# A change to a kernel

A Trainium2 kernel in raw Bass. Each change is traced through the code before it is run; then its result is given, and at the end why.

## The inputs

From the reference program:

~~~python
kernel_name = 'mk_recurrent_d2_jaxref_r8_99eb28'
~~~

The reference program's inputs, by name, type and shape:

~~~text
L0_attn_x: float32 [1, 2048, 128]
L0_attn_w_qkv: float32 [128, 384]
L0_attn_w_out: float32 [128, 128]
L0_attn_b_out: float32 [128]
L0_attn_gamma: float32 [128]
L0_attn_beta: float32 [128]
L0_ffn_attention_mask: float32 [4, 1, 512, 512]
L0_ffn_position_ids: int32 [4, 512]
L0_ffn_router_w: float32 [128, 1]
L0_ffn_router_b: float32 [1]
L0_ffn_wq: float32 [128, 128]
L0_ffn_wk: float32 [128, 128]
L0_ffn_wv: float32 [128, 128]
L0_ffn_wo: float32 [128, 128]
L0_ffn_w1: float32 [128, 512]
L0_ffn_w2: float32 [512, 128]
L0_ffn_ln1: float32 [128]
L0_ffn_ln2: float32 [128]
L1_attn_W_Q: float32 [16, 128, 64]
L1_attn_W_K: float32 [16, 128, 64]
L1_attn_W_V: float32 [16, 128, 64]
L1_attn_W_O: float32 [16, 64, 128]
L1_attn_b_Q: float32 [16, 64]
L1_attn_b_K: float32 [16, 64]
L1_attn_b_V: float32 [16, 64]
L1_attn_b_O: float32 [128]
L1_ffn_w_gate: int32 [384, 128]
L1_ffn_w_up: int32 [384, 128]
L1_ffn_w_down: int32 [128, 384]
~~~

## The kernel

This version passes the check below. Parts that the changes do not touch are left out, as marked.

~~~python
from contextlib import ExitStack
import math
import numpy as np
import concourse.bass as bass
from concourse import mybir
F32 = mybir.dt.float32
F32R = mybir.dt.float32r
BF16 = mybir.dt.bfloat16
I32 = mybir.dt.int32
ALU = mybir.AluOpType
ACT = mybir.ActivationFunctionType
AX_X = mybir.AxisListType.X
P = 128
S = 2048
D = 128
T = S // P
C = 512
NC = S // C
TC = C // P
H = 16
HD0 = D // H
PARTS = 3
ROWS0 = PARTS * PARTS * HD0
GH = 4
G = H // GH
LN_EPS = 1e-5
KERN_EPS = 1e-6
RMS_EPS = 1e-6
SEL = S // 8 - 1
SLOTS = SEL + 1
NS = SLOTS // P
SELS = [P, SEL - P]
MP = 512
MT = MP // P
F0 = 512
FT = F0 // P
# ... lines 37 to 39 left out
Q_SCALE = 1.0 / 127.0
NEG = -1e30
EXP_MAX = 80.0
class Chain:
    def __init__(self, engine, semaphore):
        self.engine, self.semaphore, self.steps = engine, semaphore, 0
    def __call__(self, instruction):
        instruction.then_inc(self.semaphore, 1)
        self.steps += 1
        self.engine.wait_ge(self.semaphore, self.steps)
def rsqrt_refine(link, nc, out, root, square, work):
    link(nc.vector.reciprocal(out, root))
    link(nc.vector.tensor_tensor(work, out, out, ALU.mult))
    link(nc.vector.tensor_tensor(work, work, square, ALU.mult))
    link(nc.vector.tensor_scalar(work, work, -0.5, 1.5, ALU.mult, ALU.add))
    link(nc.vector.tensor_tensor(out, out, work, ALU.mult))
class Shared:
    pass
def prepare(nc, a, sh):
    with ExitStack() as ctx:
        def sb(name, shape, dt=F32):
            return ctx.enter_context(nc.sbuf_tensor(name, shape, dt))
        def sem(name):
            return ctx.enter_context(nc.semaphore(name))
# ... lines 64 to 97 left out
        def _(sp):
            for c in range(NC):
                sp.dma_start(sh.x[:, c * TC:(c + 1) * TC, :], x_view[:, c * TC:(c + 1) * TC, :])\
                    .then_inc(x_loaded[c], 16)
            sp.dma_start(wqkv[:, :], a["L0_attn_w_qkv"]).then_inc(w_loaded, 16)
            for m in range(2):
                for n in range(PARTS):
                    last = [part1_done, part2_done, part3_done][n]
                    sp.wait_ge(last, NC * (m + 1))
                    sp.dma_start(sh.parts_dram[m, n], parts[:, m, n, :]).then_inc(parts_stored, 16)
            sp.wait_ge(parts_stored, 16 * 2 * PARTS)
        @block.gpsimd
        def _(pool):
            nc.gpsimd.memset(sh.ident[:, :], 0.0).then_inc(ident_zero, 1)
            nc.gpsimd.memset(sh.ones[:, :], 1.0).then_inc(cs_done, 1)
            pool.wait_ge(ident_zero, 1)
            nc.gpsimd.affine_select(out=sh.ident[:, :], in_=sh.ident[:, :], compare_op=ALU.not_equal, fill=1.0,
                                    base=0, pattern=[[-1, P]], channel_multiplier=1).then_inc(ident_done, 1)
            pool.wait_ge(w_loaded, 16)
            for m in range(3):
                nc.gpsimd.tensor_copy(w_parts[:, m, :].rearrange("d (h j) -> d h j", j=HD0),
                                      wqkv[:, :].rearrange("d (h c j) -> d c h j", c=3, j=HD0)[:, m])\
                    .then_inc(w_parted, 1)
        @block.vector
        def _(dve):
# ... lines 123 to 137 left out
            for n in range(2 * NC):
                m, c = n // NC, n % NC
                at = slice(c * C, (c + 1) * C)
                dve.wait_ge(part1_done, n + 1)
                if n >= 2:
                    dve.wait_ge(part3_done, n - 1)
                nc.vector.tensor_tensor(rest[:, n % 2, 0, :], bank[4 + n % 2], parts[:, m, 0, at],
                                        ALU.subtract).then_inc(rest1_done, 1)
                dve.wait_ge(part2_done, n + 1)
                nc.vector.tensor_tensor(parts[:, m, 2, at], rest[:, n % 2, 0, :], parts[:, m, 1, at],
                                        ALU.subtract).then_inc(part3_done, 1)
            for c in range(NC):
# ... lines 150 to 153 left out
        def _(act):
            act.wait_ge(var_done, 1)
            nc.scalar.activation(root[:, :], var_eps[:, :], ACT.Sqrt).then_inc(root_done, 1)
            for c in range(NC):
                act.wait_ge(turned, c + 1)
                nc.scalar.copy(sh.xnT[:, c * C:(c + 1) * C], bank[c]).then_inc(turned_out, 1)
            for n in range(2 * NC):
                m, c = n // NC, n % NC
                at = slice(c * C, (c + 1) * C)
                act.wait_ge(projected, n + 1)
                nc.scalar.copy(parts[:, m, 0, at], bank[4 + n % 2]).then_inc(part1_done, 1)
                act.wait_ge(rest1_done, n + 1)
                nc.scalar.copy(parts[:, m, 1, at], rest[:, n % 2, 0, :]).then_inc(part2_done, 1)
        @block.tensor
        def _(pe):
# ... lines 169 to 191 left out
def attention0(nc, a, sh):
    with ExitStack() as ctx:
        def sb(name, shape, dt=F32):
            return ctx.enter_context(nc.sbuf_tensor(name, shape, dt))
        def sem(name):
            return ctx.enter_context(nc.semaphore(name))
        VW = 32
        WR = 4
        NB = 2
        LOADS = 2 * PARTS * PARTS
        ACT_HEADS = (0, 1)
        DVE_HEADS = (2, 3)
# ... lines 204 to 227 left out
        def _(sp):
            for group in range(G):
                par = group % NB
                if group >= NB:
                    sp.wait_ge(weighted, WR + (group - NB + 1) * NC * T)
                heads = slice(group * GH * HD0, (group + 1) * GH * HD0)
                for n in range(PARTS):
                    for r in range(PARTS):
# ... lines 236 to 260 left out
            def scores(par, done, kt, qc):
                for h in range(GH):
                    if h in ACT_HEADS:
                        pe.wait_ge(act_relu, (done + kt) * len(ACT_HEADS) + ACT_HEADS.index(h) + 1)
                    else:
                        pe.wait_ge(dve_relu, (done + kt) * len(DVE_HEADS) + DVE_HEADS.index(h) + 1)
                    nc.tensor.matmul(score_bank[h], k_rows[par][0:ROWS0, h, kt * P:(kt + 1) * P],
                                     q_rows[par][0:ROWS0, h, bass.ds(qc * C, C)],
                                     start=True, stop=True).then_inc(scored, 1)
            def weigh(par, done, kt):
                pe.wait_ge(act_relu, (done + kt + 2) * len(ACT_HEADS))
                pe.wait_ge(dve_relu, (done + kt + 2) * len(DVE_HEADS))
                for h in range(GH):
                    last = nc.tensor.matmul(out_bank[h * VW:(h + 1) * VW, :], v_cols[par][:, kt, h, :],
                                            w[:, kt % WR, h, :], start=(kt == 0), stop=(kt == T - 1))
                last.then_inc(weighted, 1)
# ... lines 277 to 297 left out
        def _(act):
            with act.Fori(0, G * NC) as turn:
                for kt in range(T):
                    act.wait_ge(weighted, turn * T + (kt + 1))
                    for h in ACT_HEADS:
                        act.wait_ge(scored, turn * (T * GH) + (kt * GH + h + 1))
                        nc.scalar.activation(w[:, kt % WR, h, :], score_bank[h], ACT.Relu).then_inc(act_relu, 1)
# ... lines 305 to 327 left out
def routed0(nc, a, sh):
    with ExitStack() as ctx:
        def sb(name, shape, dt=F32):
            return ctx.enter_context(nc.sbuf_tensor(name, shape, dt))
        def sem(name):
            return ctx.enter_context(nc.semaphore(name))
        TWO_PI = (6.28125, 0.0019350051879882812, 3.019916050561733e-07)
        ROUND = 1.5 * 2.0 ** 23
        HALF = HD0 // 2
        INV_FREQ = [float(f) for f in np.float32(1.0) / np.float32(10000.0) ** (
            np.arange(0, HD0, 2, dtype=np.float32) / np.float32(HD0))]
        GELU_C = 2.0 * math.sqrt(2.0 / math.pi)
# ... lines 340 to 476 left out
        def _(dve):
# ... lines 478 to 572 left out
            def mask_scores(h):
                dve.wait_ge(scored, h + 1)
                for s in range(NS):
                    last = nc.vector.tensor_tensor_reduce(
                        out=prob[:, h, s, :], in0=bank[h % 2][:, s * SLOTS:s * SLOTS + SEL],
                        in1=mask_sel[:, s, 0:SEL], scale=1.0, scalar=-3.0e38, op0=ALU.add, op1=ALU.max,
                        accum_out=top[:, h, s:s + 1])
                link(last)
                nc.vector.tensor_scalar(top[:, h, :], top[:, h, :], -1.0, None, ALU.mult).then_inc(masked, 1)
            def take_probs(h):
                dve.wait_ge(prob_turned, h + 1)
                if h >= 4:
                    dve.wait_ge(weighted, h - 3)
                nc.vector.tensor_copy(probT[:, h % 4, :, :], bank[2 + h % 2].rearrange("p (k q) -> p k q", k=NS))\
                    .then_inc(probT_done, 1)
# ... lines 588 to 630 left out
            for c in range(NC):
                at = slice(c * TC, (c + 1) * TC)
                dve.wait_ge(sig_exp, c + 1)
                link(nc.vector.tensor_scalar(sig[:, at, :], sig[:, at, :], 1.0, None, ALU.add))
                link(nc.vector.reciprocal(sig[:, at, :], sig[:, at, :]))
                link(nc.vector.tensor_tensor(sh.g[:, at, :], sh.g[:, at, :], sig[:, at, :], ALU.mult))
        @block.scalar
        def _(act):
            for n in range(NS * NC):
                s, c = n // NC, n % NC
                act.wait_ge(placed, n + 1)
                nc.scalar.copy(onehotT[:, s, c * C:(c + 1) * C], bank[c]).then_inc(placed_out, 1)
            for n in range(2):
                act.wait_ge(cols_taken, n + 1)
                nc.scalar.copy(mask_cols[:, 2 * n:2 * n + 2, :], bank[n].rearrange("p (c s) -> p c s", c=2))\
                    .then_inc(cols_out, 1)
            act.wait_ge(square_ready, 1)
# ... lines 648 to 699 left out
            def rows(r):
                return row_last[:, :] if r == MT - 1 else onehot[:, r, :]
# ... lines 702 to 715 left out
            def turn_hn(n, turn_bank):
                for s in range(NS):
                    pe.wait_ge(hn_done, n * NS + s + 1)
                    last = nc.tensor.transpose(turn_bank[:, s * P:(s + 1) * P], hn[:, s, :], sh.ident[:, :])
                last.then_inc(hn_turned, 1)
                pe.wait_ge(hnT_done, n + 1)
# ... lines 722 to 732 left out
            def score(h):
                pe.wait_ge(qkT_done, h + 1)
                if h >= 2:
                    pe.wait_ge(masked, h - 1)
                for s in range(NS):
                    last = nc.tensor.matmul(bank[h % 2][:, s * SLOTS:s * SLOTS + SEL], qT[:, h, s * P:(s + 1) * P],
                                            kT[:, 0:SEL], start=True, stop=True)
                last.then_inc(scored, 1)
            def turn_probs(h):
                pe.wait_ge(exped, h + 1)
                if h >= 2:
                    pe.wait_ge(probT_done, h - 1)
                for k in range(NS):
                    for s in range(NS):
                        last = nc.tensor.transpose(bank[2 + h % 2][0:SELS[k], k * SLOTS + s * P:k * SLOTS + (s + 1) * P],
                                                   prob[:, h, s, k * P:k * P + SELS[k]], sh.ident[:, :])
                last.then_inc(prob_turned, 1)
            def weigh(h):
                pe.wait_ge(probT_done, h + 1)
                for s in range(NS):
                    for k in range(NS):
                        last = nc.tensor.matmul(bank[4][:, s * D + h * HD0:s * D + (h + 1) * HD0],
                                                probT[0:SELS[k], h % 4, k, s * P:(s + 1) * P],
                                                vs[0:SELS[k], k, h * HD0:(h + 1) * HD0],
                                                start=(k == 0), stop=(k == NS - 1))
                last.then_inc(weighted, 1)
# ... lines 759 to 795 left out
def join0(nc, a, sh):
    with ExitStack() as ctx:
        def sb(name, shape, dt=F32):
            return ctx.enter_context(nc.sbuf_tensor(name, shape, dt))
        def sem(name):
            return ctx.enter_context(nc.semaphore(name))
# ... lines 802 to 824 left out
        def _(sp):
            sp.dma_start(w_out[:, :], a["L0_attn_w_out"]).then_inc(w_loaded, 16)
            for n, name in enumerate(("b_out", "gamma", "beta")):
                sp.dma_start(rows[:, n, :], a["L0_attn_" + name].partition_broadcast(P)).then_inc(w_loaded, 16)
# ... lines 829 to 850 left out
        def _(act):
            for c in range(NC):
                act.wait_ge(turned, c + 1)
                nc.scalar.copy(oT[:, c * C:(c + 1) * C], bank[c]).then_inc(oT_done, 1)
            for n in range(2):
                act.wait_ge(var_done, n + 1)
                nc.scalar.activation(root[:, n, :], var_eps[:, n, :], ACT.Sqrt).then_inc(root_done, 1)
            for c in range(NC):
                act.wait_ge(xn_turned, c + 1)
                nc.scalar.copy(sh.xnT[:, c * C:(c + 1) * C], bank[c]).then_inc(xnT_done, 1)
        @block.vector
        def _(dve):
            link = Chain(dve, step)
            def moments_of(n, src):
                for t in range(T):
                    last = nc.vector.bn_stats(stats[:, t, :], src[:, t, :])
                link(last)
                for t in range(T):
                    last = nc.vector.bn_aggr(moments[:, t, :], stats[:, t, :])
                link(last)
                nc.vector.tensor_scalar(var_eps[:, n, :], moments[:, :, 1], LN_EPS, None, ALU.add)\
                    .then_inc(var_done, 1)
                dve.wait_ge(root_done, n + 1)
                rsqrt_refine(link, nc, rstd[:, n, :], root[:, n, :], var_eps[:, n, :], newton[:, :])
            def row(n):
                return rows[:, n:n + 1, :].to_broadcast([P, T, D])
            dve.wait_ge(w_loaded, 64)
            for c in range(NC):
                at = slice(c * TC, (c + 1) * TC)
                dve.wait_ge(projected, c + 1)
                last = nc.vector.tensor_tensor(y[:, at, :], bank[4 + c].rearrange("p (t d) -> p t d", d=D),
                                               sh.xa[:, at, 0:D], ALU.add)
            link(last)
            link(nc.vector.tensor_tensor(y[:, :, :], y[:, :, :], row(0), ALU.add))
# ... lines 885 to 897 left out
def gated1(nc, a, sh):
    with ExitStack() as ctx:
        def sb(name, shape, dt=F32):
            return ctx.enter_context(nc.sbuf_tensor(name, shape, dt))
        def sem(name):
            return ctx.enter_context(nc.semaphore(name))
        w_int = sb("w_int", [P, 3, F1], I32)
        w_real = sb("w_real", [P, 3, F1])
        wT = sb("wT", [P, 3, F1])
        act_gate = sb("act_gate", [P, 2, C])
        inner = sb("inner", [P, F1T, S])
        w_loaded = sem("w1_loaded")
        w_scaled = sem("w1_scaled")
        w_turned = sem("w1_turned")
        wT_done = sem("w1T_done")
        gate_done = sem("gate1_done")
        gate_act = sem("gate1_act")
        inner_done = sem("inner1_done")
        down_done = sem("down1_done")
        g_done = sem("g1_done")
        bank = sh.bank
        block = ctx.enter_context(nc.Block())
        @block.sync
        def _(sp):
            for n, name in enumerate(("w_gate", "w_up")):
                sp.dma_start(w_int[:, n, :].rearrange("p (t d) -> p t d", d=D),
                             a["L1_ffn_" + name].rearrange("(t p) d -> p t d", p=P)).then_inc(w_loaded, 16)
            sp.dma_start(w_int[:, 2, :], a["L1_ffn_w_down"]).then_inc(w_loaded, 16)
        @block.tensor
        def _(pe):
            for n in range(3):
                pe.wait_ge(w_scaled, n + 1)
                for f in range(F1T):
                    last = nc.tensor.transpose(bank[n][:, f * P:(f + 1) * P], w_real[:, n, f * P:(f + 1) * P],
                                               sh.ident[:, :])
                last.then_inc(w_turned, 1)
            pe.wait_ge(wT_done, 3)
            for f in range(F1T):
                for c in range(NC):
                    n = f * NC + c
                    if n >= 2:
                        pe.wait_ge(inner_done, n - 1)
                    for m in range(2):
                        last = nc.tensor.matmul(bank[2 * (n % 2) + m], wT[:, m, f * P:(f + 1) * P],
                                                sh.xnT[:, c * C:(c + 1) * C], start=True, stop=True)
                    last.then_inc(gate_done, 1)
            pe.wait_ge(inner_done, F1T * NC)
            for c in range(NC):
                for j in range(TC):
                    t = c * TC + j
                    for f in range(F1T):
                        last = nc.tensor.matmul(bank[4 + c][:, j * P:(j + 1) * P], inner[:, f, t * P:(t + 1) * P],
                                                wT[:, 2, f * P:(f + 1) * P], start=(f == 0), stop=(f == F1T - 1))
                last.then_inc(down_done, 1)
        @block.scalar
        def _(act):
            for n in range(3):
                act.wait_ge(w_turned, n + 1)
                nc.scalar.copy(wT[:, n, :], bank[n][:, 0:F1]).then_inc(wT_done, 1)
            for n in range(F1T * NC):
                act.wait_ge(gate_done, n + 1)
                if n >= 2:
                    act.wait_ge(inner_done, n - 1)
                nc.scalar.activation(act_gate[:, n % 2, :], bank[2 * (n % 2)], ACT.Silu).then_inc(gate_act, 1)
            for c in range(NC):
                act.wait_ge(down_done, c + 1)
                nc.scalar.activation(sh.g[:, c * TC:(c + 1) * TC, :], bank[4 + c].rearrange("p (t d) -> p t d", d=D),
                                     ACT.Silu).then_inc(g_done, 1)
        @block.vector
        def _(dve):
            dve.wait_ge(w_loaded, 48)
            for n in range(3):
                nc.vector.tensor_scalar(w_real[:, n, :], w_int[:, n, :], Q_SCALE, None, ALU.mult).then_inc(w_scaled, 1)
            for n in range(F1T * NC):
                f, c = n // NC, n % NC
                dve.wait_ge(gate_act, n + 1)
                nc.vector.tensor_tensor(inner[:, f, c * C:(c + 1) * C], act_gate[:, n % 2, :], bank[2 * (n % 2) + 1],
                                        ALU.mult).then_inc(inner_done, 1)
def one(ap, n, axis):
    if isinstance(n, int):
        return ap[n] if axis == 0 else ap[:, n]
    if axis == 0:
        return ap[bass.ds(n, 1)].rearrange("o m d -> (o m) d")
    if len(ap.shape) == 3:
        return ap[:, bass.ds(n, 1), :].rearrange("p o m -> p (o m)")
    return ap[:, bass.ds(n, 1), :, :].rearrange("p o t d -> p (o t) d")
def column(bias, m, h, part):
    return bias[part, m, h:h + 1] if isinstance(h, int) else bias[part, m, bass.ds(h, 1)]
def attention1(nc, a, sh, out):
    with ExitStack() as ctx:
        def sb(name, shape, dt=F32):
            return ctx.enter_context(nc.sbuf_tensor(name, shape, dt))
        def sem(name):
            return ctx.enter_context(nc.semaphore(name))
        W = HD1
        TOP, LOW = slice(0, W), slice(W, 2 * W)
        PR = 4
        LEAD = 2
        SCALE = 1.0 / math.sqrt(HD1)
        PAIRS = [(qc, j) for qc in range(NC) for j in range(2 * qc + 2)]
        NPAIR = len(PAIRS)
        BODY = 2
        maxima = [[("maximum", (i, c)) for i in range(qc * TC, (qc + 1) * TC) for c in range(qc + 1)]
                  for qc in range(NC)]
        UNIT = [("project", 0), ("project", 1)] + maxima[0]
        for qc in range(1, NC):
            UNIT += [("project", qc + 1)] if qc + 1 < NC else []
            UNIT += maxima[qc][:5] + [("turn", qc - 1)] + maxima[qc][5:]
        UNIT += [("turn", NC - 1)]
        UNITS = len(UNIT)
        PROJECT = [UNIT.index(("project", c)) for c in range(NC)]
        TURN = [UNIT.index(("turn", c)) for c in range(NC)]
        GAPS = 4
        HOLD = {"project": 4, "maximum": 2, "turn": 3}
        READY = 8
        SPREAD = (NPAIR - 2) * GAPS
        slot_units = [[] for _ in range(NPAIR * GAPS)]
        BANK, free, ready = [], [0, 0], {}
        for u, (kind, what) in enumerate(UNIT):
            after = {"project": 0, "maximum": ready.get(("project", what[0] // TC)) if kind == "maximum" else 0,
                     "turn": ready.get(("chunk", what))}[kind]
            b = 0 if free[0] <= free[1] else 1
            slot = min(max(u * SPREAD // UNITS, free[b], after, 0), NPAIR * GAPS - 1)
            BANK.append(b)
            slot_units[slot].append(u)
            free[b] = slot + HOLD[kind]
            if kind == "project":
                ready[kind, what] = slot + READY
            elif kind == "maximum":
                ready["chunk", what[0] // TC] = slot + HOLD[kind] + 2
        FREED = [BANK[:u + 1].count(BANK[u]) for u in range(UNITS)]
        BANK_FREES = [BANK.count(b) for b in range(2)]
        CHUNK_END = [(qc + 1) * (qc + 2) - 1 for qc in range(NC)]
        MIX_STEP = [min(n + 1, NPAIR - 1) for n in CHUNK_END]
        SUM_STEP = [min(n + 2, NPAIR - 1) for n in CHUNK_END]
        wkq = [sb(f"wkq{n}", [P, 2 * W]) for n in range(2)]
        wo = sb("wo", [P, H, D])
        bias = sb("bias", [P, H])
        row_o = sb("row_o", [P, D])
        q_hi = [sb(f"q_hi{n}", [P, S], F32R) for n in range(2)]
        k_both = [sb(f"k_both{n}", [P, S], F32R) for n in range(2)]
        q_lo = [sb(f"q_lo{n}", [P, S], F32R) for n in range(2)]
        k_hi = [sb(f"k_hi{n}", [P, S], F32R) for n in range(2)]
        causal = sb("causal", [P, P], BF16)
        never = sb("never", [P, P], BF16)
        ident_b = sb("ident_b", [P, P], BF16)
        v_all = sb("v_all", [P, H, T, W])
        v_head = [sb(f"v_head{n}", [P, T, W]) for n in range(2)]
        prob = sb("prob1", [P, PR, 2, C])
        acc = sb("acc", [P, 2, C])
        z = sb("z", [P, C])
        part_max = sb("part_max", [P, T, NC])
        neg_max = sb("neg_max", [P, T])
        inv = sb("inv", [P, TC])
        attn = sh.xa[:, :, 0:D]
        rows = prob[:, 0, :, :].rearrange("p m c -> p (m c)")
        bias_rows = acc[0:H, 0, 0:2 * W]
        wv = v_head[0][:, :, :].rearrange("p t d -> p (t d)")
        bias_loaded = sem("bias_loaded")
        wv_loaded = sem("wv_loaded")
        rows_loaded1 = sem("rows_loaded1")
        wo_loaded = sem("wo_loaded")
        qk_loaded = [sem(f"qk_loaded{n}") for n in range(2)]
        v_loaded = [sem(f"v_loaded{n}") for n in range(2)]
        consts_set = sem("consts1_set")
        pool_step = sem("pool1_step")
        bias_turned = sem("bias_turned")
        bias_done = sem("bias_done")
        v_projected = sem("v1_projected")
        v_done = sem("v1_done")
        prep_filled = sem("prep_filled")
        prep_freed = [sem(f"prep_freed{b}") for b in range(2)]
        act_split = sem("act_split")
        doubled = sem("doubled")
        max_done = sem("max_done")
        part_step = sem("part_step")
        st_filled = sem("st_filled")
        exp_done = sem("exp_done")
        weighted = sem("weighted1")
        summed = sem("summed")
        z_copied = sem("z_copied")
        mixed = sem("mixed1")
        inv_done = sem("inv_done")
        sum_done = sem("sum_done")
        added = sem("added")
        result_step = sem("result_step")
        act_passed = sem("act_passed")
        result_done = sem("result_done")
        stored = sem("stored")
        bank = sh.bank
        st_slot = [sh.psum[:, 2 * n:2 * n + 2, :] for n in range(2)]
        v_bank = bank[0:4]
        prep_bank = bank[4:6]
        sum_bank = prep_bank[0]
        out_bank = bank[6]
        mix_bank = bank[7]
        block = ctx.enter_context(nc.Block())
        def first_column(qc, j, m=0):
            return max(0, (2 * j + m) * P - qc * C)
        def wait_freed(engine, h, u):
            engine.wait_ge(prep_freed[BANK[u]], h * BANK_FREES[BANK[u]] + FREED[u])
        def heads(engine, body):
            with engine.Fori(0, H // BODY - 1) as n:
                for p in range(BODY):
                    body(engine.snap(n * BODY + p), p, True)
            for p in range(BODY):
                body(H - BODY + p, p, p < BODY - 1)
        def ahead(h, p, n, more):
            if n + LEAD < NPAIR:
                return [(h, p, n + LEAD)]
            return [(h + 1, 1 - p, n + LEAD - NPAIR)] if more else []
        @block.sync
        def _(sp):
            for m, name in enumerate(("b_K", "b_Q")):
                sp.dma_start(bias_rows[:, m * W:(m + 1) * W], a["L1_attn_" + name]).then_inc(bias_loaded, 16)
            sp.dma_start(wv.rearrange("m (h d) -> m h d", d=W), a["L1_attn_W_V"].rearrange("h m d -> m h d"))\
                .then_inc(wv_loaded, 16)
            def load_qk(h, p):
                for n, name in enumerate(("W_K", "W_Q")):
                    sp.dma_start(wkq[p][:, n * W:(n + 1) * W], one(a["L1_attn_" + name], h, 0))\
                        .then_inc(qk_loaded[p], 16)
            def load_v(h, p):
                sp.dma_start(v_head[p][:, :, :], one(v_all, h, 1)).then_inc(v_loaded[p], 16)
            load_qk(0, 0)
            sp.dma_start(rows[:, :], a["L1_attn_b_V"].rearrange("h d -> (h d)").partition_broadcast(P))\
                .then_inc(rows_loaded1, 16)
            sp.dma_start(row_o[:, :], a["L1_attn_b_O"].partition_broadcast(P)).then_inc(rows_loaded1, 16)
            load_qk(1, 1)
            for n in range(2):
                sp.dma_start(wo[n * W:(n + 1) * W, :, :], a["L1_attn_W_O"].rearrange("h d m -> d h m"))\
                    .then_inc(wo_loaded, 16)
            sp.wait_ge(v_done, 2 * T)
            for h in range(2):
                load_v(h, h)
            with sp.Fori(0, H // BODY - 1) as n:
                for p in range(BODY):
                    h = sp.snap(n * BODY + p)
                    sp.wait_ge(prep_filled, h * UNITS + (PROJECT[-1] + 1))
                    load_qk(h + 2, p)
                    sp.wait_ge(weighted, (h + 1) * NPAIR + PR)
                    load_v(h + 2, p)
            for c in range(NC):
                sp.wait_ge(result_done, c + 1)
                sp.dma_start(out[0].rearrange("(t p) d -> p t d", p=P)[:, c * TC:(c + 1) * TC, :],
                             attn[:, c * TC:(c + 1) * TC, :]).then_inc(stored, 16)
            sp.wait_ge(stored, 16 * NC)
        @block.gpsimd
        def _(pool):
            pool.sem_inc(exp_done, 2)
            pool.sem_inc(weighted, PR)
            pool.sem_inc(summed, PR)
            pool.sem_inc(sum_done, 2)
            pool.sem_inc(mixed, 1)
            pool.sem_inc(inv_done, 1)
            pool.sem_inc(z_copied, 1)
            pool.sem_inc(added, 1)
            link = Chain(pool, pool_step)
            link(nc.gpsimd.memset(causal[:, :], 0.0))
            link(nc.gpsimd.affine_select(out=causal[:, :], in_=causal[:, :], compare_op=ALU.is_ge, fill=NEG,
                                         base=0, pattern=[[-1, P]], channel_multiplier=1))
            link(nc.gpsimd.memset(never[:, :], NEG))
            link(nc.gpsimd.tensor_copy(ident_b[:, :], sh.ident[:, :]))
            for n in range(2):
                last = nc.gpsimd.memset(k_hi[n][W:W + 1, :].bitcast(F32), 1.0)
            last.then_inc(consts_set, 1)
            def body(h, p, more):
                for n, (qc, j) in enumerate(PAIRS):
                    pool.wait_ge(exp_done, h * NPAIR + (n + 3))
                    pair = prob[:, n % PR, :, :]
                    sums = acc[:, qc % 2, :]
                    if j == 0:
                        pool.wait_ge(sum_done, h * NC + (qc + 1))
                        nc.gpsimd.tensor_tensor(sums, pair[:, 0, :], pair[:, 1, :], ALU.add).then_inc(summed, 1)
                    else:
                        q0, q1 = first_column(qc, j), first_column(qc, j, 1)
                        pool.wait_ge(summed, h * NPAIR + (n + PR))
                        nc.gpsimd.tensor_tensor(sums[:, q0:C], sums[:, q0:C], pair[:, 0, q0:C], ALU.add)\
                            .then_inc(part_step, 1)
                        pool.wait_ge(part_step, h * (NPAIR - NC) + (n - qc))
                        nc.gpsimd.tensor_tensor(sums[:, q1:C], sums[:, q1:C], pair[:, 1, q1:C], ALU.add)\
                            .then_inc(summed, 1)
            heads(pool, body)
        @block.tensor
        def _(pe):
            pe.wait_ge(bias_loaded, 32)
            nc.tensor.transpose(mix_bank[:, 0:H], bias_rows, sh.ident[0:H, 0:H]).then_inc(bias_turned, 1)
            def project_v(u):
                t, n = u // 2, u % 2
                if u >= len(v_bank):
                    pe.wait_ge(v_done, u - len(v_bank) + 1)
                nc.tensor.matmul(v_bank[u % len(v_bank)], sh.xnT[:, t * P:(t + 1) * P], wv[:, n * C:(n + 1) * C],
                                 start=True, stop=True).then_inc(v_projected, 1)
            def prepare_unit(h, p, u, sums=None):
                kind, what = UNIT[u]
                to = prep_bank[BANK[u]]
                before = FREED[u] - 1
                if before or not (isinstance(h, int) and h == 0):
                    pe.wait_ge(prep_freed[BANK[u]], h * BANK_FREES[BANK[u]] + before)
                if sums is not None:
                    pe.wait_ge(inv_done, sums)
                if kind == "project":
                    last = nc.tensor.matmul(to, wkq[p][:, :], sh.xnT[:, what * C:(what + 1) * C],
                                            start=True, stop=True)
                elif kind == "maximum":
                    i, c = what
                    if c == 0 and i % TC == 0:
                        wait_freed(pe, h, PROJECT[i // TC])
                        pe.wait_ge(doubled, h * NC + (i // TC + 1))
                    n = min(C, (i + 1) * P - c * C)
                    diagonal = c == i // TC
                    last = nc.tensor.matmul(to[:, 0:n], q_hi[p][:, i * P:(i + 1) * P], k_both[p][:, c * C:c * C + n],
                                            start=True, stop=not diagonal)
                    if diagonal:
                        last = nc.tensor.matmul(to[:, n - P:n], ident_b[:, :], causal[:, :], start=False, stop=True)
                else:
                    pe.wait_ge(max_done, h * NC + (what + 1))
                    for j in range(TC):
                        t = what * TC + j
                        last = nc.tensor.transpose(to[0:1, j * P:(j + 1) * P], neg_max[:, t:t + 1], sh.ident[:, :])
                last.then_inc(prep_filled, 1)
            def score_half(h, p, n, m):
                qc, j = PAIRS[n]
                if m == 0:
                    pe.wait_ge(exp_done, h * NPAIR + (n + 1))
                    if j == 0:
                        wait_freed(pe, h, TURN[qc])
                q0 = first_column(qc, j, m)
                at = slice(qc * C + q0, (qc + 1) * C)
                kt = slice((2 * j + m) * P, (2 * j + m + 1) * P)
                bank_m = st_slot[n % 2][:, m, :]
                diagonal = j >= 2 * qc
                if diagonal and m == 1:
                    nc.tensor.matmul(bank_m[:, q0 - P:q0], ident_b[:, :], never[:, :], start=True, stop=True)
                nc.tensor.matmul(bank_m[:, q0:C], k_both[p][:, kt], q_hi[p][:, at], start=True, stop=False)
                last = nc.tensor.matmul(bank_m[:, q0:C], k_hi[p][0:W + 1, kt], q_lo[p][0:W + 1, at],
                                        start=False, stop=not diagonal)
                if diagonal:
                    last = nc.tensor.matmul(bank_m[:, q0:q0 + P], causal[:, :], ident_b[:, :], start=False, stop=True)
                if m == 1:
                    last.then_inc(st_filled, 1)
            def weigh(h, p, n):
                qc, j = PAIRS[n]
                pe.wait_ge(exp_done, h * NPAIR + (n + 3))
                if j == 0:
                    pe.wait_ge(z_copied, h * NC + (qc + 1))
                for m in range(2):
                    q0 = 0 if j == 0 else first_column(qc, j, m)
                    last = nc.tensor.matmul(out_bank[m * W:(m + 1) * W, q0:C], v_head[p][:, 2 * j + m, :],
                                            prob[:, n % PR, m, q0:C], start=(j == 0), stop=(j == 2 * qc + 1))
                last.then_inc(weighted, 1)
            def mix(h, qc):
                turn = h * NC + qc
                pe.wait_ge(z_copied, turn + 2)
                pe.wait_ge(added, turn + 1)
                for j in range(TC):
                    last = nc.tensor.matmul(mix_bank[:, j * P:(j + 1) * P], z[:, j * P:(j + 1) * P], one(wo, h, 1),
                                            start=True, stop=True)
                last.then_inc(mixed, 1)
            def take_sums(h, qc, before):
                pe.wait_ge(prep_freed[0], before)
                pe.wait_ge(inv_done, h * NC + (qc + 1))
                pe.wait_ge(summed, h * NPAIR + (CHUNK_END[qc] + 1 + PR))
                for j in range(TC):
                    last = nc.tensor.matmul(sum_bank[:, j:j + 1], acc[:, qc % 2, j * P:(j + 1) * P], sh.ones[:, 0:1],
                                            start=True, stop=True)
                last.then_inc(sum_done, 1)
            pe.wait_ge(wv_loaded, 16)
            pe.wait_ge(rows_loaded1, 32)
            pe.wait_ge(consts_set, 1)
            pe.wait_ge(bias_done, 1)
            pe.wait_ge(qk_loaded[0], 32)
            for s in range(NPAIR * GAPS):
                if s % 2 == 0 and s < 4 * T:
                    project_v(s // 2)
                for u in slot_units[s]:
                    prepare_unit(0, 0, u)
            pe.wait_ge(v_done, 2 * T)
            pe.wait_ge(wo_loaded, 32)
            for n in range(LEAD):
                for m in range(2):
                    score_half(0, 0, n, m)
            def body(h, p, more):
                pe.wait_ge(v_loaded[p], (h + (2 - p)) * 8)
                if more:
                    pe.wait_ge(qk_loaded[1 - p], (h + (p + 2)) * 16)
                freed = 0
                sums = h * NC + 1
                for n, (qc, j) in enumerate(PAIRS):
                    for gap in range(GAPS):
                        if gap == 1:
                            weigh(h, p, n)
                        if gap >= 2:
                            for args in ahead(h, p, n, more):
                                score_half(*args, gap - 2)
                        if more:
                            for u in slot_units[n * GAPS + gap]:
                                if BANK[u] == 0:
                                    prepare_unit(h + 1, 1 - p, u, sums)
                                    freed, sums = FREED[u], None
                                else:
                                    prepare_unit(h + 1, 1 - p, u)
                    if n in MIX_STEP:
                        mix(h, MIX_STEP.index(n))
                    if n in SUM_STEP:
                        take_sums(h, SUM_STEP.index(n), (h + 1) * BANK_FREES[0] + freed)
                        sums = h * NC + (SUM_STEP.index(n) + 2)
            heads(pe, body)
        @block.scalar
        def _(act):
            act.wait_ge(bias_turned, 1)
            nc.scalar.copy(bias[:, :], mix_bank[:, 0:H]).then_inc(bias_done, 1)
            act.wait_ge(bias_done, 1)
            def prepare_unit(h, p, u):
                kind, what = UNIT[u]
                src = prep_bank[BANK[u]]
                if kind != "maximum":
                    at = slice(what * C, (what + 1) * C)
                    act.wait_ge(prep_filled, h * UNITS + (u + 1))
                    act.sem_inc(act_passed, 1)
                if kind == "project":
                    bias_k = bias[TOP, h:h + 1] if isinstance(h, int) else bias[TOP, bass.ds(h, 1)]
                    bias_q = bias[LOW, h:h + 1] if isinstance(h, int) else bias[LOW, bass.ds(h, 1)]
                    nc.scalar.activation(k_both[p][TOP, at], src[TOP, :], ACT.Identity, bias=bias_k)\
                        .then_inc(act_split, 1)
                    nc.scalar.activation(q_hi[p][LOW, at], src[LOW, :], ACT.Identity, bias=bias_q)\
                        .then_inc(act_split, 1)
                    act.wait_ge(act_split, (h * NC + (what + 1)) * 2)
                    nc.scalar.copy(k_hi[p][TOP, at], k_both[p][TOP, at])
                    nc.scalar.copy(q_hi[p][TOP, at], q_hi[p][LOW, at]).then_inc(doubled, 1)
                elif kind == "turn":
                    nc.scalar.copy(q_lo[p][W:W + 1, at], src[0:1, :]).then_inc(prep_freed[BANK[u]], 1)
            def exponentials(h, n):
                qc, j = PAIRS[n]
                q0 = first_column(qc, j)
                act.wait_ge(st_filled, h * NPAIR + (n + 1))
                act.wait_ge(weighted, h * NPAIR + (n + 1))
                act.wait_ge(summed, h * NPAIR + (n + 1))
                nc.scalar.activation(prob[:, n % PR, :, q0:C], st_slot[n % 2][:, :, q0:C], ACT.Exp, scale=SCALE)\
                    .then_inc(exp_done, 1)
            for s in range(NPAIR * GAPS):
                for u in slot_units[s]:
                    prepare_unit(0, 0, u)
            for n in range(LEAD):
                exponentials(0, n)
            def body(h, p, more):
                for n in range(NPAIR):
                    for gap in range(GAPS):
                        if more:
                            for u in slot_units[n * GAPS + gap]:
                                prepare_unit(h + 1, 1 - p, u)
                    for head, _, pair in ahead(h, p, n, more):
                        exponentials(head, pair)
            heads(act, body)
        @block.vector
        def _(dve):
            link = Chain(dve, result_step)
            dve.wait_ge(rows_loaded1, 32)
            link(nc.vector.tensor_copy(attn[:, :, :], row_o[:, :].unsqueeze(1).to_broadcast([P, T, D])))
            dve.wait_ge(bias_done, 1)
            def bias_v(u):
                t, n = u // 2, u % 2
                half = slice(n * H // 2, (n + 1) * H // 2)
                dve.wait_ge(v_projected, u + 1)
                nc.vector.tensor_tensor(v_all[:, half, t, :], v_bank[u % len(v_bank)].rearrange("p (h d) -> p h d", d=W),
                                        rows[:, n * C:(n + 1) * C].rearrange("p (h d) -> p h d", d=W), ALU.add)\
                    .then_inc(v_done, 1)
            def prepare_unit(h, p, u):
                kind, what = UNIT[u]
                src = prep_bank[BANK[u]]
                if kind == "project":
                    at = slice(what * C, (what + 1) * C)
                    bias_k = bias[TOP, h:h + 1] if isinstance(h, int) else bias[TOP, bass.ds(h, 1)]
                    bias_q = bias[LOW, h:h + 1] if isinstance(h, int) else bias[LOW, bass.ds(h, 1)]
                    dve.wait_ge(act_split, (h * NC + what) * 2 + 1)
                    nc.vector.scalar_tensor_tensor(out=k_both[p][LOW, at], in0=src[TOP, :], scalar=bias_k,
                                                   in1=k_both[p][TOP, at].bitcast(F32),
                                                   op0=ALU.add, op1=ALU.subtract)
                    dve.wait_ge(act_split, (h * NC + (what + 1)) * 2)
                    nc.vector.scalar_tensor_tensor(out=q_lo[p][TOP, at], in0=src[LOW, :], scalar=bias_q,
                                                   in1=q_hi[p][LOW, at].bitcast(F32),
                                                   op0=ALU.add, op1=ALU.subtract)\
                        .then_inc(prep_freed[BANK[u]], 1)
                elif kind == "maximum":
                    i, c = what
                    n = min(C, (i + 1) * P - c * C)
                    dve.wait_ge(prep_filled, h * UNITS + (u + 1))
                    nc.vector.tensor_reduce(part_max[:, i, c:c + 1], src[:, 0:n], AX_X, ALU.max)\
                        .then_inc(prep_freed[BANK[u]], 1)
                    if (i + 1) % TC == 0 and c == i // TC:
                        for b in range(2):
                            wait_freed(dve, h, max(v for v in range(u + 1) if BANK[v] == b and UNIT[v][0] == "maximum"))
                        if not (isinstance(h, int) and h == 0):
                            dve.wait_ge(prep_filled, (h - 1) * UNITS + (TURN[c] + 1))
                        tiles = slice(c * TC, (c + 1) * TC)
                        nc.vector.tensor_reduce(neg_max[:, tiles], part_max[:, tiles, 0:c + 1], AX_X, ALU.max,
                                                negate=True).then_inc(max_done, 1)
            def copy_out(h, qc):
                turn = h * NC + qc
                dve.wait_ge(weighted, h * NPAIR + (CHUNK_END[qc] + 1 + PR))
                dve.wait_ge(mixed, turn + 1)
                nc.vector.tensor_copy(z[:, :], out_bank).then_inc(z_copied, 1)
            def add(h, qc):
                turn = h * NC + qc
                dve.wait_ge(sum_done, turn + 3)
                nc.vector.reciprocal(inv[:, :], sum_bank[:, 0:TC]).then_inc(inv_done, 1)
                dve.wait_ge(inv_done, turn + 2)
                dve.wait_ge(mixed, turn + 2)
                for j in range(TC):
                    t = qc * TC + j
                    last = nc.vector.scalar_tensor_tensor(out=attn[:, t, :], in0=mix_bank[:, j * P:(j + 1) * P],
                                                          scalar=inv[:, j:j + 1], in1=attn[:, t, :],
                                                          op0=ALU.mult, op1=ALU.add)
                last.then_inc(added, 1)
            def finish(qc):
                at = slice(qc * TC, (qc + 1) * TC)
                dve.wait_ge(added, (H - 1) * NC + (qc + 2))
                link(nc.vector.tensor_tensor(attn[:, at, :], attn[:, at, :], sh.g[:, at, :], ALU.mult))
                nc.vector.tensor_tensor(attn[:, at, :], attn[:, at, :], sh.x[:, at, :], ALU.add)\
                    .then_inc(result_done, 1)
            for s in range(NPAIR * GAPS):
                if s % 2 == 0 and s < 4 * T:
                    bias_v(s // 2)
                for u in slot_units[s]:
                    prepare_unit(0, 0, u)
            def body(h, p, more):
                for n in range(NPAIR):
                    for gap in range(GAPS):
                        if gap == 1 and n in CHUNK_END:
                            copy_out(h, CHUNK_END.index(n))
                        if more:
                            for u in slot_units[n * GAPS + gap]:
                                prepare_unit(h + 1, 1 - p, u)
                    if n in SUM_STEP:
                        add(h, SUM_STEP.index(n))
                        if isinstance(h, int) and h == H - 1:
                            finish(SUM_STEP.index(n))
            heads(dve, body)
INPUTS = [
    "L0_attn_x", "L0_attn_w_qkv", "L0_attn_w_out", "L0_attn_b_out", "L0_attn_gamma", "L0_attn_beta",
    "L0_ffn_attention_mask", "L0_ffn_position_ids", "L0_ffn_router_w", "L0_ffn_router_b", "L0_ffn_wq", "L0_ffn_wk",
    "L0_ffn_wv", "L0_ffn_wo", "L0_ffn_w1", "L0_ffn_w2", "L0_ffn_ln1", "L0_ffn_ln2",
    "L1_attn_W_Q", "L1_attn_W_K", "L1_attn_W_V", "L1_attn_W_O", "L1_attn_b_Q", "L1_attn_b_K", "L1_attn_b_V",
    "L1_attn_b_O", "L1_ffn_w_gate", "L1_ffn_w_up", "L1_ffn_w_down",
]
def build(nc, a, out):
    with ExitStack() as ctx:
        sh = Shared()
        def sb(name, shape, dt=F32):
            return ctx.enter_context(nc.sbuf_tensor(name, shape, dt))
# ... lines 1447 to 1452 left out
        sh.psum = ctx.enter_context(nc.psum_tensor("psum", [P, 8, C], F32))
        sh.bank = [sh.psum[:, b, :] for b in range(8)]
        sh.parts_dram = nc.dram_tensor("parts_dram", [2, PARTS, D, S], BF16, kind="Internal").ap()
        with ExitStack() as layer0:
            sh.v0 = layer0.enter_context(nc.sbuf_tensor("v0", [P, T, D], F32))
            sh.o0 = layer0.enter_context(nc.sbuf_tensor("o0", [P, T, H, HD0], F32))
# ... lines 1459 to 1464 left out
def kernel(**inputs):
# ... lines 1466 to 1469 left out
    for name in INPUTS:
        array = np.ascontiguousarray(inputs[name])
        arrays["in_" + name] = array
        a[name] = nc.dram_tensor("in_" + name, array.shape, mybir.dt.from_np(array.dtype), kind="ExternalInput").ap()
    out = nc.dram_tensor("out", (1, S, D), F32, kind="ExternalOutput").ap()
# ... lines 1475 to 1478 left out
~~~

## The check

Each version is built for the chip and then run in the instruction-level simulator with its race detector on. The run must end, and the outputs must be finite and agree with the reference within bounds. A version can fail by a data race, a semaphore race, a deadlock, NaN or inf, wrong values, a read of memory that it has not written, or a refusal by the build. The simulator fills memory that was never written with NaN and refuses most reads of bytes that still belong to an earlier tile. The race detector takes semaphore waits and drains, with what follows from them, as order. Queue order serves between TensorE's matmuls and transposes, except in the row-tile case below; on another engine it does not order a compute instruction's write after an earlier compute instruction's read, whatever the distance. It also counts as data races, when nothing orders them, two engines on one PSUM bank and 32-partition quadrant, reads included; two matmuls from different row tiles of one tiling mode into one bank and quadrant; and two Pool instructions in which different Q7 cores both read or both write the same 16 partitions, the cores being counted from each operand's start partition. A wait on an engine's compute instruction covers its earlier compute instructions. Most reads of SBUF or PSUM bytes last written under another tensor's name are refused, padding included.

## Change 1, to the kernel above

~~~diff
--- before.py
+++ after.py
@@ -1009,7 +1009,7 @@
         TURN = [UNIT.index(("turn", c)) for c in range(NC)]
         GAPS = 4
         HOLD = {"project": 4, "maximum": 2, "turn": 3}
-        READY = 8
+        READY = 12
         SPREAD = (NPAIR - 2) * GAPS
         slot_units = [[] for _ in range(NPAIR * GAPS)]
         BANK, free, ready = [], [0, 0], {}
@@ -1118,6 +1118,12 @@
                         .then_inc(qk_loaded[p], 16)
             def load_v(h, p):
                 sp.dma_start(v_head[p][:, :, :], one(v_all, h, 1)).then_inc(v_loaded[p], 16)
+            def double_high(h, p, c):
+                at = slice(c * C, (c + 1) * C)
+                sp.wait_ge(act_split, (h * NC + c) * 2 + 1)
+                sp.dma_start(k_hi[p][TOP, at].bitcast(F32), k_both[p][TOP, at].bitcast(F32)).then_inc(doubled, 16)
+                sp.wait_ge(act_split, (h * NC + c) * 2 + 2)
+                sp.dma_start(q_hi[p][TOP, at].bitcast(F32), q_hi[p][LOW, at].bitcast(F32)).then_inc(doubled, 16)
             load_qk(0, 0)
             sp.dma_start(rows[:, :], a["L1_attn_b_V"].rearrange("h d -> (h d)").partition_broadcast(P))\
                 .then_inc(rows_loaded1, 16)
@@ -1126,6 +1132,8 @@
             for n in range(2):
                 sp.dma_start(wo[n * W:(n + 1) * W, :, :], a["L1_attn_W_O"].rearrange("h d m -> d h m"))\
                     .then_inc(wo_loaded, 16)
+            for c in range(NC):
+                double_high(0, 0, c)
             sp.wait_ge(v_done, 2 * T)
             for h in range(2):
                 load_v(h, h)
@@ -1134,8 +1142,12 @@
                     h = sp.snap(n * BODY + p)
                     sp.wait_ge(prep_filled, h * UNITS + (PROJECT[-1] + 1))
                     load_qk(h + 2, p)
+                    for c in range(NC):
+                        double_high(h + 1, 1 - p, c)
                     sp.wait_ge(weighted, (h + 1) * NPAIR + PR)
                     load_v(h + 2, p)
+            for c in range(NC):
+                double_high(H - 1, (H - 1) % 2, c)
             for c in range(NC):
                 sp.wait_ge(result_done, c + 1)
                 sp.dma_start(out[0].rearrange("(t p) d -> p t d", p=P)[:, c * TC:(c + 1) * TC, :],
@@ -1202,7 +1214,7 @@
                     i, c = what
                     if c == 0 and i % TC == 0:
                         wait_freed(pe, h, PROJECT[i // TC])
-                        pe.wait_ge(doubled, h * NC + (i // TC + 1))
+                        pe.wait_ge(doubled, (h * NC + (i // TC + 1)) * 32)
                     n = min(C, (i + 1) * P - c * C)
                     diagonal = c == i // TC
                     last = nc.tensor.matmul(to[:, 0:n], q_hi[p][:, i * P:(i + 1) * P], k_both[p][:, c * C:c * C + n],
@@ -1321,9 +1333,6 @@
                         .then_inc(act_split, 1)
                     nc.scalar.activation(q_hi[p][LOW, at], src[LOW, :], ACT.Identity, bias=bias_q)\
                         .then_inc(act_split, 1)
-                    act.wait_ge(act_split, (h * NC + (what + 1)) * 2)
-                    nc.scalar.copy(k_hi[p][TOP, at], k_both[p][TOP, at])
-                    nc.scalar.copy(q_hi[p][TOP, at], q_hi[p][LOW, at]).then_inc(doubled, 1)
                 elif kind == "turn":
                     nc.scalar.copy(q_lo[p][W:W + 1, at], src[0:1, :]).then_inc(prep_freed[BANK[u]], 1)
             def exponentials(h, n):
~~~

### Trace

1. The diff, in order.
 - `READY = 8` becomes 12: it moves units in `slot_units`, and so possibly `BANK` and `FREED`.
 - SP gains `double_high`: per chunk, two DMAs into `k_hi[p][TOP, at]` and `q_hi[p][TOP, at]`, each `.then_inc(doubled, 16)`, gated by `act_split`.
 - SP calls it for head 0 before `v_done`, for head h+1 in the loop, and for head H-1 after the loop.
 - PE's wait on `doubled` is scaled to `(h * NC + (i // TC + 1)) * 32`.
 - ACT loses its wait on `act_split` and its two copies.

2. READY: does the table keep unit order and fit? NC=4 gives NPAIR = 2+4+6+8 = 20, 80 slots, SPREAD 72, and UNITS = 4+40+4 = 48.
 - u0 is project 0 at slot 0 on bank 0; u1 is project 1 at slot 1 on bank 1. u2 and u3 wait for readiness at 0+12 and land at 12; u4 and u5 land at 14.
 - Project 2 (u6) lands at 16, ready at 28. u13, u14, u15 land at 24, 25, 26. Project 3 (u16) lands at 27, ready at 39. u17, the first maximum of chunk 2, lands at 28, u18 at 30, and turn 1 (u22) at 34.
 - From u28 the spread of 1.5 slots per unit governs again (42, 43). u46 lands at 69, and turn 3 (u47) at 69+2+2 = 73.
 - Slots never fall as u rises, so `prep_filled` counts keep matching u+1, and 73 is below 79. All three engines walk this same table, so the move closes.

3. Are the new DMAs legal? Source and destination are both bitcast to F32, so no cast happens on an SP-issued DMA. TOP is partitions 0 to 63, and the q copy goes from 64-127 to 0-63, which a DMA may do. 64 partitions divide by 16, so all 16 engines carry data. A bitcast write into `k_hi` already exists in `nc.gpsimd.memset(k_hi[n][W:W + 1, :].bitcast(F32), 1.0)`, on row 64, outside TOP. Legality closes.

4. Does each DMA read finished data? For head 0, chunk 0, SP waits for `act_split` at 1 (after the `k_both` write), then 2 (after `q_hi[LOW]`). Chunk 3 uses 7 and 8; head 15 chunk 3 uses 127 and 128. ACT alone increments `act_split`, twice per chunk and in chunk order, so those values name the right instructions.

5. The removed ACT wait guarded only ACT's own reads of `k_both` and `q_hi`, which left with it. DVE keeps `dve.wait_ge(act_split, (h * NC + (what + 1)) * 2)` before its subtraction and before freeing the bank. ACT's next project waits on `prep_filled`. Nothing else leaned on the removed wait.

6. Could SP block the pipeline?
 - Head 0: the loads of `wv`, `rows`, `wkq` and `wo` are issued before `double_high(0, 0, c)`. PE's prelude needs no `v_loaded`, so `act_split` reaches 8 and SP goes on.
 - Loop trip h=0: head 1's projections run inside body 0, needing `qk_loaded[1]` (already issued) and `v_loaded[0]` (issued before the loop). The middle trip h=7 doubles head 8, whose weights were loaded on trip 6. The last trip, h=13, doubles head 14 and loads head 15's weights and V. Head 15 is doubled afterwards, during body 14.
 - Heads covered: 0, 1 to 14, 15. The total on `doubled` is 64 × 32 = 2048; the last PE wait is (15·4+4)·32 = 2048. No cycle appears.

7. Overwrites: head h+2 reuses head h's buffers. Its splits follow PE's projection for h+2, which PE issues in body h+1, after head h's score matmuls. TensorE matmuls complete in program order, and ACT waits on `prep_filled`. That direction closes, and head h's full count was awaited by its chunk 3 maximum.

8. Does PE's count identify the DMAs it needs? The first maximum, (0, 0), waits for `doubled` ≥ 32. The intended 32 is 16 from chunk 0's k copy plus 16 from chunk 0's q copy. The question is whether chunk 1's increments can arrive before that wait passes.
 - UNIT begins `("project", 0), ("project", 1)`, so PE issues project 1 at slot 1, ahead of the wait at slot 12.
 - ACT's project 1 waits only for `prep_filled` 2, then takes `act_split` to 3 and 4. ACT no longer has any link to chunk 0's doubling.
 - SP, having issued chunk 0's two DMAs, waits for `act_split` 3 and issues chunk 1's k copy. `double_high` contains no wait on `doubled`.
 So three or four DMAs on one semaphore can be in flight while PE waits for 32.

9. Does the SP queue order their completions? The Trainium skill's DMA page says completion is not FIFO per issuing engine, and that two DMAs in flight sharing one semaphore can let a wait pass before the earlier has landed. With per-engine increments, a mixture of k0's, q0's and k1's makes 32 with part of q0 still missing. PE would then read `q_hi[0][:, 0:128]` over all 128 partitions while its TOP half is still being written. The passing code avoids this pattern: `x_loaded[c]` is one semaphore per chunk, and `stored` is awaited only as a total.

10. Is it closed on later chunks? Project 2 (u6) precedes the chunk 1 wait at u7 for 64, and project 3 (u16) precedes the chunk 2 wait at u17 for 96, so both repeat the overlap. Only chunk 3's wait for 128 takes a full total: head 1's project 0 is issued by PE after it. Each head repeats the fault.

11. Which label comes first? The wait itself can be met by different increments on any schedule, since no order exists between chunk 1's increments and the wait for 32. The unordered access to `q_hi` TOP follows from it and could instead be reported as a data race. Stale or NaN data would need real late landing: slots 1 to 12 give the DMAs time, so values may well be right in a plain run. The forecast is a semaphore race on `doubled` at head 0's first maximum.

Verdict before the run: it fails with a semaphore race (chance of passing: 8 in 100).

### Result

The version failed with a semaphore race.

~~~text
SemaphoreRace: PE (I-4008) waits for semaphore $223 doubled >= 32, which can be met by SP (I-3207) (incremented it to 16), SP (I-3209) (incremented it to 32) and also by SP (I-3211) (incremented it to 48), SP (I-3213) (incremented it to 64): on hardware the wait may pass after either.
~~~

## Trying a fix

Step 8 found it: PE (I-4008) is head 0's wait for `doubled` >= 32. SP I-3207 and I-3209 are chunk 0's k and q copies, reaching 16 and 32; I-3211 and I-3213 are chunk 1's, reaching 48 and 64, ordered after neither the wait nor those increments.

~~~diff
--- before.py
+++ after.py
@@ -1125,4 +1125,5 @@
                 sp.wait_ge(act_split, (h * NC + c) * 2 + 2)
                 sp.dma_start(q_hi[p][TOP, at].bitcast(F32), q_hi[p][LOW, at].bitcast(F32)).then_inc(doubled, 16)
+                sp.wait_ge(doubled, (h * NC + (c + 1)) * 32)
             load_qk(0, 0)
             sp.dma_start(rows[:, :], a["L1_attn_b_V"].rearrange("h d -> (h d)").partition_broadcast(P))\
~~~

SP now waits for both copies of a chunk before it issues the next, across heads too, so every later increment follows those that PE's wait counts. The totals match: 32 per chunk, 2048 at the end. SP waits only on DMAs already issued, so no cycle is added, and the next weight load is issued before a trip's doublings. What remains is a fault hidden by this message, in buffer reuse or the moved slots; the recount finds none. Chance of passing: 90 in 100.

The patched version passed the check.

The pass confirms that nothing else in the change stopped the check; the patched version was not run on a chip. The patch cures the fault: chunk c+1's copies are issued only once chunk c's have landed. It gives up the overlap between chunks. `load_v` already came after chunk 3's copies, because PE takes its full-total wait on `doubled` before the last matmuls behind the `v_done` and `weighted` counts that SP awaits. Two semaphores alternating by chunk, as `qk_loaded` does by head, would keep the overlap; that was not tried.

## Why change 1 failed

Where DMAs count on one semaphore, an increment that a count wait did not count is safe only when ordered after the wait, or after the increments that it counted. Queue order on SP gives neither: by the Trainium skill's DMA page, completion is not FIFO per issuing engine. Before the change one in-order engine, ACT, raised `doubled` once per chunk.

The hazard is real on a chip: PE could read the TOP half of `q_hi` before it lands. The same page reports stale data from this pattern on trn2. No chip run of this kernel is shown: not run.

The trace in hindsight. The forecast was right, and by the right cause. Step 8 decided it, step 9 supplied the rule, and step 10 correctly found chunks 1 and 2 repeating the overlap.

One false detail, in step 2: "From u28 the spread of 1.5 slots per unit governs again". It already governs at u27: 27·72//48 = 40, while its bank is free at 39. The conclusion that slots never fall as u rises still holds.

The result settles that the checker names the semaphore rather than the dependent access to `q_hi`. The patched version keeps the DMAs and READY = 12, so the conclusions of steps 2 to 7 held as far as the simulator shows. The deciding steps 8 to 10 rested on no left-out lines; step 3's 64 partitions are `HD1`, whose value is not printed but follows from `bias_v`, where 8 heads fill `C` = 512 columns.

To carry over. When copies move from an in-order engine to DMAs that count on one semaphore, check whether the next chunk's DMAs can be issued before the wait for the current chunk, or before the current chunk's DMAs have landed; if they can be issued before both, a cumulative count does not identify which DMA landed.
